# A change to a kernel

A Trainium2 kernel in raw Bass. Each change is traced through the code before it is run; then its result is given, and at the end why.

## The inputs

The reference program's inputs, by name, type and shape:

~~~text
x: float32 [3125, 256]
src: int32 [50000]
dst: int32 [50000]
edge_attr_64: float32 [50000, 64]
edge_weight: float32 [50000]
edge_weight_n2: float32 [50000]
L0_gnn_gamma: float32 [256]
L0_gnn_beta: float32 [256]
L0_gnn_W_in: float32 [256, 256]
L0_gnn_b_in: float32 [256]
L0_gnn_W_out: float32 [256, 256]
L0_gnn_b_out: float32 [256]
L0_gnn_W_x2i: float32 [512, 512]
L0_gnn_b_x2i: float32 [512]
L0_gnn_W_h2h: float32 [256, 512]
L1_gnn_Wl: float32 [3, 256, 256]
L1_gnn_bl: float32 [3, 256]
L1_gnn_Wr: float32 [3, 256, 256]
L1_gnn_We: float32 [3, 256, 64]
L1_gnn_be: float32 [3, 256]
L2_gnn_W_pre: float32 [256, 256]
L2_gnn_b_pre: float32 [256]
L2_gnn_W1: float32 [256, 256]
L2_gnn_b1: float32 [256]
L2_gnn_W2: float32 [256, 256]
L2_gnn_b2: float32 [256]
L2_gnn_W_post: float32 [256, 256]
L2_gnn_b_post: float32 [256]
L3_gnn_W: float32 [256, 256]
L3_gnn_b: float32 [256]
L3_gnn_gamma: float32 [256]
L3_gnn_beta: float32 [256]
~~~

## The kernel

This version passes the check below. Parts that the changes do not touch are left out, as marked.

~~~python
import math
from contextlib import ExitStack
import concourse.bass as bass
from concourse import mybir
F32 = mybir.dt.float32
F16 = mybir.dt.float16
BF16 = mybir.dt.bfloat16
I32 = mybir.dt.int32
U32 = mybir.dt.uint32
ALU = mybir.AluOpType
ACT = mybir.ActivationFunctionType
AX = mybir.AxisListType
P = 125
EPS = 1e-5
WIDE = 4
EC = 8
PIECES = 5
# ... lines 18 to 20 left out
def build_gnn(nc, x, src, dst, edge_attr, edge_w, edge_w2, gamma0, beta0, W_in, b_in, W_out, b_out, W_x2i, b_x2i,
              W_h2h, Wl, bl, Wr, We, be, W_pre, b_pre, W1, b1, W2, b2, W_post, b_post, W3, b3, gamma3, beta3, out):
    N, D = x.shape
    NT = N // P
    E, EA = edge_attr.shape
    EM = E // 128
    TAIL = E - EM * 128
    ET = EM + 1
    CH = -(-ET // EC)
    in_chunk = lambda c: min(EC, ET - EC * c)
    COLS = WIDE * P
    LAYERS = Wl.shape[0]
    RANGES = [(r * WIDE, min(WIDE, NT - r * WIDE)) for r in range(-(-NT // WIDE))]
    NR = len(RANGES)
    ROWS = NT // PIECES
    K0 = 120
    ZERO, REPEAT = 1000, 6
    SLAB = 128 * ZERO * REPEAT
    DUMP = N * N + 2 * N
    LAST = RANGES[-1][1] * P
    TILED = NT * 128
# ... lines 42 to 58 stand in the diff
    STEPS = [(p, r) for p in range(1, 7) for r in range(NR)]
    LAST_OF = {s: m for m, s in enumerate(STEPS)}
    EPI = [(p, r) for p in range(7) for r in range(NR)]
    OUTS = {0: ["O"], 1: ["O"], 2: ["O"], 3: ["O", "O2"], 4: ["O"], 5: ["O", "O2"], 6: []}
    TRS = {0: [], 1: ["T"], 2: ["T"], 3: ["T", "T2"], 4: [], 5: ["T2"], 6: []}
    TR_AT = places(["w%d" % i for i in range(3 * LAYERS)] + [("feat", t) for t in range(NT)]
# ... lines 65 to 77 left out
    with ExitStack() as ctx:
        def sb(name, shape, dt=F32):
            return ctx.enter_context(nc.sbuf_tensor(name, shape, dt))
        def sem(name):
            return ctx.enter_context(nc.semaphore(name))
        psum = ctx.enter_context(nc.psum_tensor("psum", [128, 8, 512], F32))
        FR = sb("FR", [128, 2 * NT * D])
        AR = sb("AR", [128, 2 * NT * D])
        Q = sb("Q", [128, 11000])
        SA = sb("SA", [128, N])
# ... lines 88 to 93 left out
        ident = sb("ident", [128, 128])
        ident16 = sb("ident16", [128, 128], F16)
# ... lines 96 to 99 left out
        Xn = nat(Q[0:P, 0:NT * D])
        Bn = [nat(AR[0:P, i * NT * D:(i + 1) * NT * D]) for i in range(2)]
        feat = [FR[0:P, b * NT * D:(b + 1) * NT * D].bitcast(F16).rearrange("p (t c f) -> p t c f", t=NT, c=2) for b in range(2)]
# ... lines 103 to 150 left out
        peaks_a = tiny(2 * (PEAK_LOADS + 1), 128).rearrange("p (s i) -> p s i", s=2)
        top = tiny(2 * NR)
        low_, most, top1 = tiny(1), tiny(1), tiny(1)
        scale, unscale, power, no_scale = tiny(1, 128), tiny(1, 128), tiny(1, 128), tiny(1, 128)
        unscale0, scale_a, unscale_a, power_a = tiny(1, 128), tiny(1, 128), tiny(1, 128), tiny(1, 128)
# ... lines 156 to 158 left out
        peak_a = tiny(1, 128)
# ... lines 160 to 171 left out
        trp = psum[:, 4:6, 0:512]
# ... lines 173 to 177 left out
        ETP = EC * CH
        cell_f, cell_neg, cell_less, dump, dst_c, free = (carve(ETP) for _ in range(6))
# ... lines 180 to 182 left out
        ded_s = [carve(88) for _ in range(2)]
        w_now = [carve(5).bitcast(BF16) for _ in range(4)]
        upper = carve(64).bitcast(BF16)
        own = carve(1)
        zero_block = SA[:, 0:ZERO]
        weights = SA[:, ZERO:ZERO + 5 * ETP].bitcast(BF16).rearrange("p (t c) -> p t c", c=10)
        hT = lambda t: Q[:, XW + (t % 4) * 2 * P:XW + (t % 4 + 1) * 2 * P].rearrange("p (h n) -> p h n", h=2)
        qo = XW + 8 * P
# ... lines 191 to 202 stand in the diff
        ones = gate[0:P, 0, 0:P]
        attr32 = [Q[:, s * EC * EA:(s + 1) * EC * EA].rearrange("p (k a) -> p k a", k=EC) for s in range(2)]
        attr16 = [Q[:, (2 + s) * EC * EA:(3 + s) * EC * EA].bitcast(F16).rearrange("p (k c a) -> p k c a", k=EC, c=2) for s in range(2)]
# ... lines 206 to 219 stand in the diff
        d_before = lambda t: ded(t // EC)[:, 80 + t % EC:81 + t % EC]
        in_acc = psum[:, 0:2, 0:COLS]
        out_acc = psum[:, 2:4, 0:COLS]
        deg_acc = psum[:, 4, 0:COLS]
        turn = [psum[0:P, 5 + s, :].bitcast(F16).rearrange("p (k c n) -> p k c n", k=WIDE, c=2)[:, :, :, 0:P] for s in range(2)]
        def slot(m, j):
            w = RANGES[STEPS[m][1]][1] * P
# ... lines 227 to 233 stand in the diff
                 "hi_ready lo_ready count_ready step_done turned in_read deg_read out_mm out_added deg_staged "
                 "first_scale gates gate_used mv_ready std_ready norm_ready agr_ready agg_ready piece_used "
# ... lines 236 to 245 stand in the diff
        load_in = [sem(f"load_in{s}") for s in range(PIECES)]
        wide_in = [sem(f"wide_in{s}") for s in range(4)]
        deg_kept = [sem(f"deg_kept{s}") for s in range(2)]
        kept_by = lambda s, sweeps: 16 * sweeps * len(range(s, NR, 2))
        epi_in = [sem(f"epi_in{s}") for s in range(2)]
        in_landed = {0: 16 * ((ET + 1) // 2), 1: 16 * (ET // 2)}
# ... lines 252 to 261 left out
        attr_main = edge_attr[0:EM * 128, :].rearrange("(p t) a -> p t a", p=128)
        by_node = lambda m: m.rearrange("(t p) f -> p t f", p=P)
# ... lines 264 to 300 left out
        def _(sp):
            for a, b in ((src_i, src), (dst_i, dst), (w_e1, edge_w), (w_e2, edge_w2)):
                sp.dma_start(a[:, 0:EM], b[0:EM * 128].rearrange("(p t) -> p t", p=128)).then_inc(S["edges_in"], 16)
                sp.dma_start(a[0:TAIL, EM:ET], b[EM * 128:E].rearrange("(p t) -> p t", p=TAIL), allow_slow_non_contiguous=True).then_inc(S["edges_in"], 16)
            sp.wait_ge(S["zeros"], 1)
# ... lines 306 to 326 stand in the diff
                    sp.dma_start(attr32[c % 2][0:TAIL, n], edge_attr[EM * 128:E, :]).then_inc(attr_in[c % 2], 16)
            for s in range(2):
                sp.wait_ge(landed[s], in_landed[s])
            sp.wait_ge(S["s_ready"], 2)
# ... lines 331 to 345 left out
            def load_epilogue(r):
                t0, nt = RANGES[r]
# ... lines 348 to 416 left out
        def _(pool):
# ... lines 418 to 423 left out
            pool.affine_select(out=upper_f, in_=upper_f, compare_op=ALU.is_gt, fill=0.0,
                               base=0, pattern=[[1, 128]], channel_multiplier=-1).then_inc(S["masks"], 1)
            pool.wait_ge(S["masks"], 3)
            pool.tensor_copy(upper, upper_f).then_inc(S["masks"], 1)
            pool.tensor_copy(ident16[:, :], ident[:, :]).then_inc(S["masks"], 1)
            pool.iota(iota_f, pattern=[[1, N]], base=-(N // 2), channel_multiplier=0, allow_small_or_imprecise_dtypes=True).then_inc(S["iota_ready"], 1)
            pool.wait_ge(S["iota_ready"], 1)
            pool.tensor_copy(iota16, iota_f.rearrange("p (a b) -> p a b", b=NT)).then_inc(S["iota_ready"], 1)
            pool.dma_start(gamma_b, gamma0.unsqueeze(0).to_broadcast([P, D])).then_inc(S["norm_in"], 16)
            pool.dma_start(beta_b, beta0.unsqueeze(0).to_broadcast([P, D])).then_inc(S["norm_in"], 16)
            for i_, v in enumerate((b_pre, b1, b2, b3, gamma3, beta3, be[0], be[1], be[2])):
                pool.dma_start(cols[:, i_, :], v.rearrange("(h p) -> p h", p=128), allow_slow_non_contiguous=True).then_inc(S["ocol"], 16)
            r1 = lambda v: v.unsqueeze(0)
            pool.wait_ge(S["ones_ready"], 2)
            for q in (0, 32, 64):
                row = lambda b: brow[q + b:q + b + 1, 0:D]
# ... lines 440 to 445 stand in the diff
                if k == 0:
                    pool.wait_ge(S["vals_ready"], c + 1)
                if t >= 2:
                    pool.wait_ge(landed[t % 2], 16 * (t // 2))
                pool.indirect_dma_start(out=cell_mat, out_offset=bass.IndirectOffsetOnAxis(ap=at[c % VALS][:, k:k + 1], axis=0),
                                        in_=vals[c % VALS][:, k], in_offset=None, compute_op=ALU.add).then_inc(landed[t % 2], 16)
# ... lines 452 to 459 left out
        def _(act):
            for lo, hi in ((0, K0), (K0, P)):
                act.dma_start(Xn[lo:hi], by_node(x)[lo:hi]).then_inc(S["x_in"], 16)
            for l in range(LAYERS):
                act.dma_start(raw_l[:, l], wv(Wl[l])).then_inc(S["raw_in"], 16)
                act.dma_start(raw_r[:, l], wv(Wr[l])).then_inc(S["raw_in"], 16)
                for q in range(2):
# ... lines 467 to 478 stand in the diff
                act.activation(wt, trp[:, i_ % 2, :].rearrange("p (k n) -> p k n", k=2), ACT.Copy).then_inc(S["tr_read"], 1)
            for l in range(LAYERS):
                act.wait_ge(S["tr_done"], TR_AT["w%d" % (2 * LAYERS + l)])
                act.activation(wE[:, l * D:(l + 1) * D], trp[:, l % 2, 0:D], ACT.Copy).then_inc(S["tr_read"], 1)
            act.wait_ge(S["stat"], 1)
            act.activation(var_b, var_b, ACT.Sqrt, bias=eps[0:P, :]).then_inc(S["stat"], 1)
            act.wait_ge(S["stat"], 3)
            def keep(t):
                act.wait_ge(S["tr_read"], TR_AT["feat", t])
                act.dma_start(hT_d[:, :, t * P:(t + 1) * P].rearrange("h p n -> p h n"), hT(t)).then_inc(hT_out[t % 4], 16)
            for t in range(NT):
                act.wait_ge(S["tr_done"], TR_AT["feat", t])
                if t >= 4:
                    act.wait_ge(hT_out[t % 4], 16 * (t // 4))
                act.activation(hT(t), trp[:, t % 2, 0:2 * P].rearrange("p (h n) -> p h n", h=2), ACT.Copy).then_inc(S["tr_read"], 1)
                if t:
                    keep(t - 1)
                act.wait_ge(S["out_done"], OUT_AT["feat", t])
                act.activation(Bn[0][:, t], outp(t)[:, 0:D], ACT.Copy).then_inc(S["nat_ready"], 1)
                act.activation(Bn[1][:, t], outp(t)[:, D:2 * D], ACT.Copy).then_inc(S["out_read"], 1)
# ... lines 499 to 539 stand in the diff
                    act.wait_ge(S["scale_a_ready"], 1)
                n = in_chunk(c)
                act.activation(attr16[c % 2][:, 0:n, 0], attr32[c % 2][:, 0:n], ACT.Copy, scale=scale_a).then_inc(S["attr_hi"], 1)
            def sums_out(c):
                n = in_chunk(c)
                act.wait_ge(S["sum_done"], EC * c + n)
# ... lines 546 to 556 stand in the diff
                    act.activation(free[:, t:t + 1], d_claim(t), ACT.Relu, bias=1.0, scale=-1.0).then_inc(S["free_ready"], 1)
                    act.wait_ge(S["free_ready"], t + 1)
# ... lines 559 to 566 stand in the diff
            def turned(n):
                r, t = IN_STEPS[n]
                nt, tt = RANGES[r][1], t % WIDE
                act.wait_ge(S["step_done"], n + 1)
                if tt == 0 and n:
                    act.wait_ge(S["out_mm"], r * NR + t // WIDE)
                act.activation(outw[:, 0:nt, :, tt * P:(tt + 1) * P], turn[n % 2][:, 0:nt], ACT.Copy).then_inc(S["turned"], 1)
                if t == NT - 1:
                    c0, w = RANGES[r][0] * P, nt * P
                    act.activation(ain[:, :, c0:c0 + w], in_acc[:, :, 0:w], ACT.Copy, scale=unscale0).then_inc(S["in_read"], 1)
# ... lines 577 to 587 left out
            def epilogue_gates(r):
                t0, nt = RANGES[r]
# ... lines 590 to 624 left out
            def stage(p, r, s, wide):
                t0, nt = RANGES[r]
# ... lines 627 to 685 left out
            def end(wide):
# ... lines 687 to 694 left out
                def normalise(r):
                    t0, nt = RANGES[r]
                    act.wait_ge(S["last_scales"], r + 1)
                    for k in range(nt):
                        act.activation(Xn[:, t0 + k], Xn[:, t0 + k], ACT.Identity, bias=last_shift[r % 2][:, k:k + 1],
                                       scale=last_rstd[r % 2][:, k:k + 1]).then_inc(S["norm_ready"], 1)
# ... lines 701 to 708 left out
        def _(pe):
# ... lines 710 to 747 left out
            for t in range(NT + 1):
                if t < NT:
# ... lines 750 to 755 left out
                    last.then_inc(S["tr_done"], 1)
                if t:
                    u = t - 1
                    pe.wait_ge(S["tr_read"], TR_AT["feat", u])
# ... lines 760 to 763 left out
                    pe.matmul(outp(u), pick[:, 0:1].to_broadcast([96, P]), bias16[:, :], start=False, stop=True).then_inc(S["out_done"], 1)
            pe.wait_ge(S["out_read"], NT)
            pe.wait_ge(S["tr_read"], TR_AT["feat", NT - 1])
            pe.wait_ge(S["peak_ready"], 1)
            for b in range(2):
                last = pe.transpose(trp[0:1, b, 0:128], peak[:, b:b + 1], ident[:, :])
# ... lines 770 to 797 stand in the diff
                if k == 0:
                    pe.wait_ge(S["attr_lo"], c + 1)
# ... lines 800 to 822 stand in the diff
                ws = RANGES[g][1] * P
                pe.wait_ge(S["turned"], r * NT + RANGES[g][0] + RANGES[g][1])
                if i:
                    pe.wait_ge(S["out_added"], i)
                for hh in range(2):
                    f = slice(hh * 128, (hh + 1) * 128)
# ... lines 829 to 908 left out
            def piece(m, j, wide):
                p, r = STEPS[m]
                t0, nt = RANGES[r]
# ... lines 912 to 960 left out
            def transposes(p, r, s, from_):
                t0, nt = RANGES[r]
# ... lines 963 to 967 left out
            def stage(p, r, s, wide):
# ... lines 969 to 974 left out
                if s in OUTS[p]:
                    ag = agg[:, m % 2]
                    bias = None
                    if p <= 3 and s == "O":
# ... lines 979 to 982 left out
                        bias = p - 1
                    elif p == 3:
                        pe.wait_ge(S["tr_read"], TR_AT[p, r, "T2"])
                        ops = [(xT[:, hh], w_fold[:, hh]) for hh in range(2)]
                        bias = "fold"
# ... lines 988 to 990 left out
                    elif s == "O":
                        pe.wait_ge(S["agr_ready"], AGR_AT[p, r])
                        ops = [(ag[:, hh], w_post[:, hh]) for hh in range(2)]
                        bias = "post"
# ... lines 995 to 1046 left out
        def _(dve):
            links, links_at_branch = [0], []
            def link(ins):
                links[0] += 1
                ins.then_inc(S["link_s"], 1)
                dve.wait_ge(S["link_s"], links[0])
# ... lines 1053 to 1079 left out
            link(dve.scalar_tensor_tensor(out=cell_f, in0=src_f, scalar=float(COLS), in1=cell_less, op0=ALU.mult, op1=ALU.add))
            link(dve.scalar_tensor_tensor(out=cell_f, in0=dump, scalar=float(LAST - COLS), in1=cell_f, op0=ALU.mult, op1=ALU.add))
            dve.sem_inc(S["cell_ready"], 1)
            for q in range(4):
                last = dve.tensor_scalar(dump.rearrange("p (t q) -> p t q", q=4)[:, :, q], cell_f.rearrange("p (t q) -> p t q", q=4)[:, :, q],
                                         0.0, float(DUMP + 128 * q), ALU.mult, ALU.add)
# ... lines 1086 to 1092 stand in the diff
                    n = s[0].stop
                    dve.tensor_reduce(peaks_a[0:n, 0, b:b + 1] if s is tail else peaks_w[:, 0, b:b + 1], w_e[s], AX.X, ALU.max)
                    last = dve.tensor_reduce(peaks_a[0:n, 1, b:b + 1] if s is tail else peaks_w[:, 1, b:b + 1], w_e[s], AX.X, ALU.min)
            link(last)
            link(dve.tensor_tensor(peaks_w[:, 0], peaks_w[:, 0], peaks_a[:, 0, 0:2], ALU.max))
            link(dve.tensor_tensor(peaks_w[:, 1], peaks_w[:, 1], peaks_a[:, 1, 0:2], ALU.min))
            link(dve.tensor_scalar(peaks_w[:, 1], peaks_w[:, 1], -1.0, None, ALU.mult))
            link(dve.memset(peaks_a, 0.0))
            for part in range(3):
                for s in (main, tail):
                    for w_e, col in ((w_e1, 3 + part), (w_e2, 6 + part)):
                        last = dve.tensor_copy(weights[s[0], s[1], col], w_e[s])
                link(last)
                if part < 2:
                    for s in (main, tail):
# ... lines 1108 to 1113 stand in the diff
            link(dve.tensor_copy(part16[0], brow[:, :]))
            link(dve.tensor_tensor(rest, brow[:, :], part16[0], ALU.subtract))
            link(dve.tensor_copy(part16[1], rest))
            link(dve.tensor_tensor(rest, rest, part16[1], ALU.subtract))
# ... lines 1118 to 1121 left out
            dve.wait_ge(S["masks"], 5)
            link(dve.tensor_tensor(pick_f, ident[0:96, 0:6], ident[0:96, 32:38], ALU.add))
            dve.tensor_tensor(pick, pick_f, ident[0:96, 64:70], ALU.add).then_inc(S["bias_ready"], 1)
# ... lines 1125 to 1136 left out
            dve.wait_ge(S["tr_done"], 3 * LAYERS)
            dve.tensor_tensor(Bn[1], Xn, Xn, ALU.mult).then_inc(S["ones_ready"], 1)
# ... lines 1139 to 1144 left out
            dve.tensor_scalar(var_b, outp(1)[:, 0:D], 1.0 / N, None, ALU.mult).then_inc(S["stat"], 1)
            dve.wait_ge(S["stat"], 2)
            dve.wait_ge(S["norm_in"], 32)
            link(dve.reciprocal(mean_b, var_b))
            link(dve.tensor_tensor(mean_b, mean_b, gamma_b, ALU.mult))
# ... lines 1150 to 1155 stand in the diff
                for b in range(2):
                    v = Bn[b][:, g * ROWS:(g + 1) * ROWS]
                    dve.tensor_reduce(peaks_f[:, 0, g, b:b + 1], v, AX.XY, ALU.max)
                    last = dve.tensor_reduce(peaks_f[:, 1, g, b:b + 1], v, AX.XY, ALU.min)
# ... lines 1160 to 1162 left out
            dve.tensor_reduce(peak[:, 1:2], peaks_w, AX.XY, ALU.max).then_inc(S["peak_ready"], 1)
            dve.wait_ge(S["tr_done"], TR_AT["peak"])
            dve.tensor_reduce(power2[0:1, :], trp[0:1, 0:2, 0:128], AX.X, ALU.max).then_inc(S["tr_read"], 1)
            dve.wait_ge(S["tr_done"], TR_AT["peak2"])
            dve.tensor_scalar(power2, trp[:, 0, 0:2], 2.0 ** -60, 2.0 ** 60, ALU.max, ALU.min).then_inc(S["tr_read"], 1)
            dve.wait_ge(S["tr_read"], TR_AT["peak2"])
            link(dve.tensor_scalar(power2.bitcast(I32), power2.bitcast(I32), 0x7F800000, None, ALU.bitwise_and))
            link(dve.tensor_scalar(scale0.bitcast(I32), power2.bitcast(I32), -1.0, float(254 << 23), ALU.mult, ALU.add))
            dve.tensor_scalar(unscale0, power2[:, 0:1], power2[:, 1:2], 2.0 ** -14 / ROOM, ALU.mult, ALU.mult)
# ... lines 1172 to 1177 stand in the diff
                dve.wait_ge(S["feat_hi"], n + 1)
                dve.scalar_tensor_tensor(out=feat[b][:, now, 1], in0=Bn[b][:, now], scalar=scale0[0:P, 0:1], in1=feat[b][:, now, 0],
# ... lines 1180 to 1192 stand in the diff
                dve.wait_ge(S["ded_read"], c + 1)
                if c >= VALS:
                    for q in range(2):
                        dve.wait_ge(landed[q], 16 * (EC // 2) * (c - VALS + 1))
                dve.tensor_reduce(vals[s][:, 0:n], ded_s[c % 2][:, 0:9 * n].rearrange("p (k c i) -> p k c i", c=3, i=3), AX.X, ALU.add)
                link(dve.scalar_tensor_tensor(out=hold[:, 0:n], in0=ded_s[c % 2][:, 80:80 + n], scalar=0.5, in1=free[:, now], op0=ALU.is_lt, op1=ALU.mult))
                link(dve.tensor_tensor(go[:, 0:n], hold[:, 0:n], cell_less[:, now], ALU.mult))
                link(dve.tensor_tensor(at[s][:, 0:n], go[:, 0:n], dump[:, now], ALU.add))
                dve.sem_inc(S["vals_ready"], 1)
            def attr_low(c):
                n = in_chunk(c)
                dve.wait_ge(S["attr_hi"], c + 1)
                dve.scalar_tensor_tensor(out=attr16[c % 2][:, 0:n, 1], in0=attr32[c % 2][:, 0:n], scalar=scale_a, in1=attr16[c % 2][:, 0:n, 0],
                                         op0=ALU.mult, op1=ALU.subtract).then_inc(S["attr_lo"], 1)
            def one_hot(t):
# ... lines 1208 to 1248 stand in the diff
                dve.wait_ge(S["out_mm"], i + 1)
                to = aout[:, :, c0:c0 + w]
                if r == 0:
                    dve.tensor_scalar(to, out_acc[:, :, 0:w], unscale0, None, ALU.mult).then_inc(S["out_added"], 1)
                else:
                    dve.wait_ge(S["out_added"], i - NR + 1)
                    dve.scalar_tensor_tensor(out=to, in0=out_acc[:, :, 0:w], scalar=unscale0, in1=to, op0=ALU.mult, op1=ALU.add).then_inc(S["out_added"], 1)
# ... lines 1256 to 1284 left out
            def moments(p, r):
                t0, nt = RANGES[r]
# ... lines 1287 to 1306 left out
            def normal(p, r):
                t0, nt = RANGES[r]
# ... lines 1309 to 1334 left out
            def finish(m):
                p, r = STEPS[m]
                t0, w = RANGES[r][0], RANGES[r][1] * P
# ... lines 1338 to 1348 left out
            def stage(p, r, s, wide):
                t0, nt = RANGES[r]
# ... lines 1351 to 1395 left out
                    dve.tensor_reduce(most[0:1, :], trp[0:1, 0, 0:P], AX.X, ALU.max).then_inc(S["tr_read"], 1)
                    dve.wait_ge(S["tr_done"], TR_AT["M", p, 1])
                    dve.tensor_scalar(power, trp[:, 1, 0:1], 2.0 ** -60, 2.0 ** 60, ALU.max, ALU.min).then_inc(S["tr_read"], 1)
# ... lines 1399 to 1471 left out
~~~

## The check

Each version is built for the chip and then run in the instruction-level simulator with its race detector on. The run must end, and the outputs must be finite and agree with the reference within bounds. A version can fail by a data race, a semaphore race, a deadlock, NaN or inf, wrong values, a read of memory that it has not written, or a refusal by the build. The simulator fills memory that was never written with NaN and refuses most reads of bytes that still belong to an earlier tile.

## Change 1, to the kernel above

~~~diff
--- before.py
+++ after.py
@@ -42,17 +42,16 @@
     CELLS = -(-3 * (DUMP + 512) // SLAB) * SLAB // 3
     cell_mat = nc.dram_tensor("cell_mat", [CELLS, 3], F32, kind="Internal").ap()
     count_mat = nc.dram_tensor("count_mat", [1, TILED * N], F16, kind="Internal").ap()
-    cell_rows = nc.dram_tensor("cell_rows", [EC * CH, 128], F32, kind="Internal").ap()
     h_d = nc.dram_tensor("h_d", [N, D], F32, kind="Internal").ap()
     hT_d = nc.dram_tensor("hT_d", [2, 128, N], F32, kind="Internal").ap()
     deg_d = nc.dram_tensor("deg_d", [1, N], F32, kind="Internal").ap()
-    LAG_C = 6
-    LAG = EC * LAG_C
-    VALS = 6
+    VALS = 14
+    HALF = round(N * N / 2 / 4096)
+    ROUND = 1.5 * 2.0 ** 23
     AHEAD = EC + 4
     PEAK_LOADS = 13
     PEAK_TILES = EM // PEAK_LOADS
-    PEAK_SLOT, SCALE_SLOT = 37, 38
+    EARLY = 7
     IN_STEPS = [(r, t) for r in range(NR) for t in range(NT)]
     NS = len(IN_STEPS)
     GROUPS = [(r, g) for r in range(NR) for g in range(NR)]
@@ -191,12 +190,14 @@
         GAP = NT + 1
         iota16 = Q[:, qo:qo + P * GAP // 2].bitcast(F16).rearrange("p (a b) -> p a b", b=GAP)[:, :, 0:NT]
         qe = qo + P * GAP // 2
+        pieces = Q[:, qe + EC * 128:qe + EC * 128 + 512].bitcast(F16).rearrange("p (c b n) -> p c b n", c=2, b=4)
+        pick_hi = Q[:, qe + EC * 128 + 512:qe + EC * 128 + 576].bitcast(F16)
         src_i, dst_i = (Q[:, qe + i * ETP:qe + (i + 1) * ETP].bitcast(I32) for i in range(2))
         w_e1, w_e2, src_f = (Q[:, qe + i * ETP:qe + (i + 1) * ETP] for i in range(2, 5))
         iota_f = FR[:, 0:N]
         upper_f = FR[:, 3200:3328]
         gamma_b, beta_b, mean_b, var_b = (FR[0:P, 4000 + i * D:4000 + (i + 1) * D] for i in range(4))
-        cellT_s = FR[:, 6000:6512].rearrange("p (b n) -> p b n", b=4)
+        upper_half = FR[:, 6000:6512]
         raw_l = AR[:, NT * D:NT * D + LAYERS * 512].rearrange("p (l h n) -> p l h n", l=LAYERS, h=2)
         raw_r = AR[:, NT * D + LAYERS * 512:NT * D + 2 * LAYERS * 512].rearrange("p (l h n) -> p l h n", l=LAYERS, h=2)
         raw_e = AR[:, NT * D + 2 * LAYERS * 512:NT * D + 2 * LAYERS * 512 + LAYERS * 256].rearrange("p (l h n) -> p l h n", l=LAYERS, h=2)
@@ -206,14 +207,22 @@
         before = [Q[:, qe + s * EC * 64:qe + (s + 1) * EC * 64].bitcast(BF16).rearrange("p (k n) -> p k n", k=EC) for s in range(2)]
         OH = NT * (P + 1) // 2
         onehot = [AR[:, s * OH:(s + 1) * OH].bitcast(F16).rearrange("p (a b) -> p a b", b=P + 1)[:, :, 0:P] for s in range(3)]
-        peak_buf = [AR[:, s * PEAK_TILES * EA:(s + 1) * PEAK_TILES * EA] for s in range(2)]
+        peak_buf = [FR[:, 6600 + s * PEAK_TILES * EA:6600 + (s + 1) * PEAK_TILES * EA] for s in range(2)]
         ao = 3 * OH
-        rows = [AR[:, ao + s * 10 * 128:ao + (s + 1) * 10 * 128].rearrange("p (k n) -> p k n", k=10) for s in range(2)]
-        ao += 20 * 128
-        same = [AR[:, ao + s * EC * 192:ao + (s + 1) * EC * 192].bitcast(BF16).rearrange("p (k j n) -> p k j n", k=EC, j=3) for s in range(3)]
-        ao += 3 * EC * 192
+        SAME = EC * 256 + 128
+        same = [AR[:, ao + s * SAME:ao + (s + 1) * SAME].bitcast(BF16) for s in range(3)]
+        ao += 3 * SAME
+        def pairs(u, v):
+            a = 256 + (u % EC) * 512 + (v % 3 - u % 3) * 128
+            return same[u // EC % 3][:, a:a + 128]
+        def all_pairs(u):
+            a = 256 + (u % EC) * 512 - (u % 3) * 128
+            return same[u // EC % 3][:, a:a + 384]
+        own_pairs = lambda c, n: same[c % 3][:, 256:256 + EC * 512].rearrange("p (k n) -> p k n", n=512)[:, 0:n, 0:128]
+        rows = psum[:, 6, 0:384]
         apart = [AR[:, ao + s * 192:ao + (s + 1) * 192].bitcast(BF16) for s in range(2)]
-        attr_acc = [psum[:, b, 0:nt * P] for b, (_, nt) in enumerate(RANGES)]
+        attr_acc = [psum[:, b, 0:nt * P] for b, (_, nt) in enumerate(RANGES[:-1])]
+        attr_end = psum[:, 7, 384:384 + LAST]
         ded = lambda c: psum[:, 7, (c % 2) * 128:(c % 2) * 128 + 128]
         d_sum = lambda t: ded(t // EC)[:, (t % EC) * 9:(t % EC) * 9 + 9]
         d_claim = lambda t: ded(t // EC)[:, 72 + t % EC:73 + t % EC]
@@ -227,7 +236,7 @@
             return ring[:, j * ROWS * COLS // 2:(j + 1) * ROWS * COLS // 2].bitcast(F16)[:, 0:ROWS * w].rearrange("p (t n) -> p t n", t=ROWS)
         def wide_slot(n, w):
             return ring[:, (n % 4) * 3 * COLS:(n % 4) * 3 * COLS + 3 * w]
-        names = ("rows_clear norm_in bias_in zeros zeroed edges_in x_in w_in raw_in masks mask_step iota_ready prep cell_ready cells_turned cells_out "
+        names = ("rows_ready norm_in bias_in zeros zeroed edges_in x_in w_in raw_in masks mask_step iota_ready prep cell_ready pieces_step pieces_ready "
                  "ones_ready stat bias_ready tr_done tr_read out_done out_read nat_ready w_step ocol be_done be_ready "
                  "hT_kept h_kept feat_hi feat_split peak_ready scale0_ready peak_a_ready scale_a_ready peak_read "
                  "abs_done eq_done before_done claim_done free_ready w_ready sum_done ded_read vals_ready attr_hi attr_lo onehot_ready attr_done s_ready "
@@ -236,10 +245,10 @@
                  "link_s flag_ready scale_ready wE_ready max_ready split_hi split_lo w2_in deg_in row_in row_root row_ready "
                  "deg_nat_in root_ready dinv_ready edge_flags wide_deg outT_ready fin_ready last_scales y_stored").split()
         S = {n: sem(n) for n in names}
-        rows_in = [sem(f"rows_in{s}") for s in range(2)]
         hT_out = [sem(f"hT_out{s}") for s in range(4)]
         peak_in = [sem(f"peak_in{s}") for s in range(2)]
         attr_in = [sem(f"attr_in{s}") for s in range(2)]
+        early_in = [sem(f"early_in{s}") for s in range(2)]
         landed = [sem(f"landed{s}") for s in range(2)]
         cells_in = [sem(f"cells_in{s}") for s in range(3)]
         count_stored = [sem(f"count_stored{s}") for s in range(4)]
@@ -306,21 +315,8 @@
             for j in range(3 * CELLS // SLAB):
                 sp.dma_start(flat_cells[j * SLAB:(j + 1) * SLAB].rearrange("(p k a) -> p k a", p=128, k=REPEAT),
                              zero_block.unsqueeze(1).to_broadcast([128, REPEAT, ZERO])).then_inc(S["zeroed"], 16)
-            sp.wait_ge(S["feat_split"], 2 * PIECES)
-            for i in range(PEAK_LOADS):
-                if i >= 2:
-                    sp.wait_ge(S["peak_read"], i - 1)
-                sp.dma_start(peak_buf[i % 2].rearrange("p (t a) -> p t a", a=EA), attr_main[:, i * PEAK_TILES:(i + 1) * PEAK_TILES, :]).then_inc(peak_in[i % 2], 16)
-            sp.wait_ge(S["peak_read"], PEAK_LOADS - 1)
-            sp.dma_start(peak_buf[PEAK_LOADS % 2][0:TAIL, 0:EA], edge_attr[EM * 128:E, :]).then_inc(peak_in[PEAK_LOADS % 2], 16)
-            for lo, hi in ((0, K0), (K0, P)):
-                sp.dma_start(by_node(h_d)[lo:hi], Xn[lo:hi]).then_inc(S["h_kept"], 16)
-            sp.wait_ge(S["h_kept"], 32)
-            for c in range(CH):
-                if c >= 2:
-                    sp.wait_ge(S["attr_lo"], c - 1)
-                else:
-                    sp.wait_ge(S["scale_a_ready"], 1)
+            for c in range(EARLY, CH):
+                sp.wait_ge(S["attr_lo"], c - 1)
                 n = min(EC, EM - EC * c)
                 sp.dma_start(attr32[c % 2][:, 0:n], attr_main[:, EC * c:EC * c + n, :]).then_inc(attr_in[c % 2], 16)
                 if n < EC:
@@ -440,6 +436,24 @@
                 for a, v in ((row(0), b_in), (brow[q:q + 1, D:2 * D], b_out), (brow[q + 1:q + 2, :], b_x2i),
                              (row(2), bl[0]), (row(3), bl[1]), (row(4), bl[2]), (row(5), b_post)):
                     pool.dma_start(a, r1(v)).then_inc(S["bias_in"], 16)
+            def load_peaks(i):
+                pool.dma_start(peak_buf[i % 2].rearrange("p (t a) -> p t a", a=EA), attr_main[:, i * PEAK_TILES:(i + 1) * PEAK_TILES, :]).then_inc(peak_in[i % 2], 16)
+            for i in range(2):
+                load_peaks(i)
+            pool.wait_ge(S["stat"], 3)
+            for lo, hi in ((0, K0), (K0, P)):
+                pool.dma_start(by_node(h_d)[lo:hi], Xn[lo:hi]).then_inc(S["h_kept"], 16)
+            for i in range(2, PEAK_LOADS):
+                pool.wait_ge(S["peak_read"], i - 1)
+                load_peaks(i)
+            pool.wait_ge(S["peak_read"], PEAK_LOADS - 1)
+            pool.dma_start(peak_buf[PEAK_LOADS % 2][0:TAIL, 0:EA], edge_attr[EM * 128:E, :]).then_inc(peak_in[PEAK_LOADS % 2], 16)
+            pool.wait_ge(S["h_kept"], 32)
+            pool.wait_ge(S["tr_done"], TR_AT["feat", NT - 1])
+            for c in range(EARLY):
+                if c >= 2:
+                    pool.wait_ge(S["attr_lo"], c - 1)
+                pool.dma_start(attr32[c % 2], attr_main[:, EC * c:EC * c + EC, :]).then_inc(early_in[c % 2], 16)
             pool.wait_ge(S["zeroed"], 16 * (3 * CELLS // SLAB))
             for t in range(ET):
                 c, k = divmod(t, EC)
@@ -467,12 +481,6 @@
                     act.dma_start(raw_e[:, l, :, q * EA:(q + 1) * EA], wv(We[l])).then_inc(S["raw_in"], 16)
             for a, w in ((w_io[:, :, 0:D], W_in), (w_io[:, :, D:2 * D], W_out), (w_x2i, W_x2i), (w_h2h, W_h2h)):
                 act.dma_start(a, wv(w)).then_inc(S["w_in"], 16)
-            act.wait_ge(S["cell_ready"], 2)
-            act.activation(cellT_s[:, 0:3], psum[:, 0, 0:3 * 128].rearrange("p (b n) -> p b n", b=3), ACT.Copy).then_inc(S["cells_turned"], 1)
-            act.activation(cellT_s[0:ET - 384, 3], psum[0:ET - 384, 0, 384:512], ACT.Copy).then_inc(S["cells_turned"], 1)
-            act.wait_ge(S["cells_turned"], 2)
-            act.dma_start(cell_rows[0:384, :].rearrange("(b p) n -> p b n", p=128), cellT_s[:, 0:3]).then_inc(S["cells_out"], 16)
-            act.dma_start(cell_rows[384:ET, :], cellT_s[0:ET - 384, 3]).then_inc(S["cells_out"], 16)
             for i_ in range(2 * LAYERS):
                 act.wait_ge(S["tr_done"], TR_AT["w%d" % i_])
                 wt = (w_lT if i_ < LAYERS else w_rT)[i_ % LAYERS]
@@ -499,41 +507,31 @@
             keep(NT - 1)
             act.wait_ge(S["scale0_ready"], 1)
             act.wait_ge(S["iota_ready"], 2)
-            act.wait_ge(S["cells_out"], 32)
             for n in range(2 * PIECES):
                 b, g = divmod(n, PIECES)
                 now = slice(g * ROWS, (g + 1) * ROWS)
+                if n == PIECES:
+                    act.wait_ge(S["peak_read"], PEAK_LOADS + 1)
                 act.activation(feat[b][:, now, 0], Bn[b][:, now], ACT.Copy, scale=scale0[0:P, 0:1]).then_inc(S["feat_hi"], 1)
             act.wait_ge(S["feat_split"], 2 * PIECES)
-            def load_rows(c):
-                if c >= 2:
-                    act.wait_ge(S["abs_done"], EC * (c - 1))
-                a, b = max(EC * c - 1, 0), min(EC * c + EC + 1, ET)
-                i_ = a - (EC * c - 1)
-                act.dma_start(rows[c % 2][:, i_:i_ + b - a], cell_rows[a:b, :].unsqueeze(0).to_broadcast([128, b - a, 128])).then_inc(rows_in[c % 2], 16)
-            for c in range(2):
-                load_rows(c)
             def distance(t):
-                c, k = divmod(t, EC)
-                if k == 0:
-                    act.wait_ge(rows_in[c % 2], 16 * (c // 2 + 1))
+                act.wait_ge(S["rows_ready"], min(max(t + 2, 3), ET))
                 if t >= 2:
                     act.wait_ge(S["eq_done"], t - 1)
-                act.activation(apart[t % 2].rearrange("p (j n) -> p j n", j=3), rows[c % 2][:, k:k + 3], ACT.Abs,
-                               bias=cell_neg[:, t:t + 1]).then_inc(S["abs_done"], 1)
-                if k == 1 and 0 <= c + 1 < CH and c:
-                    load_rows(c + 1)
+                act.activation(apart[t % 2], rows, ACT.Abs, bias=cell_neg[:, t:t + 1]).then_inc(S["abs_done"], 1)
             def equal(t):
-                c, k = divmod(t, EC)
                 act.wait_ge(S["abs_done"], t + 1)
-                act.activation(same[c % 3][:, k], apart[t % 2].rearrange("p (j n) -> p j n", j=3), ACT.Relu, bias=1.0, scale=-1.0).then_inc(S["eq_done"], 1)
+                act.activation(all_pairs(t), apart[t % 2], ACT.Relu, bias=1.0, scale=-1.0).then_inc(S["eq_done"], 1)
             def step_equal(t):
                 if t + 1 < ET:
                     distance(t + 1)
                 if t < ET:
                     equal(t)
             def attr_hi(c):
-                act.wait_ge(attr_in[c % 2], 16 * (c // 2 + 1) + (16 if c == CH - 1 else 0))
+                if c < EARLY:
+                    act.wait_ge(early_in[c % 2], 16 * (c // 2 + 1))
+                else:
+                    act.wait_ge(attr_in[c % 2], 16 * len(range(EARLY + (c - EARLY) % 2, c + 1, 2)) + (16 if c == CH - 1 else 0))
                 if c >= 2:
                     act.wait_ge(S["attr_done"], EC * (c - 1))
                 if c == 0:
@@ -546,11 +544,12 @@
                 if c >= 2:
                     act.wait_ge(S["vals_ready"], c - 1)
                 act.activation(ded_s[c % 2], ded(c)[:, 0:88], ACT.Copy).then_inc(S["ded_read"], 1)
-            act.wait_ge(S["rows_clear"], 1)
+            act.wait_ge(S["feat_split"], 2 * PIECES)
+            attr_hi(0)
             distance(0)
             for t in range(AHEAD):
                 step_equal(t)
-            for t in range(ET + LAG):
+            for t in range(EC * CH + 1):
                 c, k = divmod(t, EC)
                 if t < ET:
                     act.wait_ge(S["claim_done"], t + 1)
@@ -559,8 +558,8 @@
                     act.activation(w_now[t % 4][:, 0:9], weights[:, t, 0:9], ACT.Copy, scale=free[:, t:t + 1]).then_inc(S["w_ready"], 1)
                 if k == 0 and 1 <= c <= CH:
                     sums_out(c - 1)
-                if k == 3 and 0 <= c + 1 - LAG_C < CH:
-                    attr_hi(c + 1 - LAG_C)
+                if k == 3 and c + 1 < CH:
+                    attr_hi(c + 1)
                 step_equal(t + AHEAD)
             act.wait_ge(S["attr_done"], ET)
             act.activation(SA[:, 0:4 * COLS].rearrange("p (b n) -> p b n", b=4), psum[:, 0:4, 0:COLS], ACT.Copy, scale=unscale_a).then_inc(S["s_ready"], 1)
@@ -770,28 +769,30 @@
             last.then_inc(S["tr_done"], 1)
             pe.wait_ge(S["tr_read"], TR_AT["peak"])
             pe.matmul(trp[:, 0, 0:2], ident[0:1, 0:1].to_broadcast([1, 128]), power2[0:1, :], start=True, stop=True).then_inc(S["tr_done"], 1)
+            pe.wait_ge(S["tr_read"], TR_AT["peak2"])
+            pe.wait_ge(S["peak_a_ready"], 1)
+            pe.transpose(trp[0:1, 0, 0:128], peak_a, ident[:, :]).then_inc(S["tr_done"], 1)
+            pe.wait_ge(S["tr_read"], TR_AT["peak_a"])
+            pe.matmul(trp[:, 1, 0:1], ident[0:1, 0:1].to_broadcast([1, 128]), power_a[0:1, :], start=True, stop=True).then_inc(S["tr_done"], 1)
             def claim(t):
                 if t == 0:
                     pe.wait_ge(S["eq_done"], 1)
                     pe.wait_ge(S["be_ready"], 1)
-                    pe.matmul(d_claim(0), same[0][:, 0, 1], weights[:, 0, 1:2], start=True, stop=True, skip_group_check=True).then_inc(S["claim_done"], 1)
+                    pe.matmul(d_claim(0), pairs(0, 0), weights[:, 0, 1:2], start=True, stop=True, skip_group_check=True).then_inc(S["claim_done"], 1)
                     return
                 u = t - 1
                 pe.wait_ge(S["w_ready"], t)
-                pe.matmul(d_claim(t), same[u // EC % 3][:, u % EC, 2], w_now[u % 4][:, 0:1], start=True, stop=True, skip_group_check=True).then_inc(S["claim_done"], 1)
+                pe.matmul(d_claim(t), pairs(u, t), w_now[u % 4][:, 0:1], start=True, stop=True, skip_group_check=True).then_inc(S["claim_done"], 1)
             def sums(t):
                 c, k = divmod(t, EC)
-                pe.wait_ge(S["w_ready"], t + 1)
                 if k == 0:
                     pe.wait_ge(S["before_done"], c + 1)
-                    if c:
-                        pe.wait_ge(S["ded_read"], c)
                 two = t + 1 < ET
-                pe.matmul(d_sum(t), same[c % 3][:, k, 1], w_now[t % 4][:, 0:9], start=True, stop=not two, skip_group_check=True)
+                pe.matmul(d_sum(t), pairs(t, t), w_now[t % 4][:, 0:9], start=True, stop=not two, skip_group_check=True)
                 if two:
                     v = t + 1
                     pe.wait_ge(S["eq_done"], v + 1)
-                    pe.matmul(d_sum(t), same[v // EC % 3][:, v % EC, 0], weights[:, v, 0:9], start=False, stop=True, skip_group_check=True)
+                    pe.matmul(d_sum(t), pairs(v, t), weights[:, v, 0:9], start=False, stop=True, skip_group_check=True)
                 pe.matmul(d_before(t), before[c % 2][:, k], w_now[t % 4][:, 0:1], start=True, stop=True, skip_group_check=True).then_inc(S["sum_done"], 1)
             def attributes(t):
                 c, k = divmod(t, EC)
@@ -800,23 +801,38 @@
                 pe.wait_ge(S["onehot_ready"], t + 1)
                 own_attr = attr16[c % 2][:, k].rearrange("p c a -> p (c a)")
                 for a, (t0, nt) in zip(attr_acc, RANGES):
-                    last = pe.matmul(a, own_attr, onehot[t % 3][:, t0:t0 + nt], start=t == 0, stop=t == ET - 1, skip_group_check=True)
-                last.then_inc(S["attr_done"], 1)
-            for t in range(ET + LAG):
-                if t == SCALE_SLOT + 1:
-                    pe.wait_ge(S["tr_read"], TR_AT["peak2"])
-                    pe.wait_ge(S["peak_a_ready"], 1)
-                    pe.transpose(trp[0:1, 0, 0:128], peak_a, ident[:, :]).then_inc(S["tr_done"], 1)
-                    pe.wait_ge(S["tr_read"], TR_AT["peak_a"])
-                    pe.matmul(trp[:, 1, 0:1], ident[0:1, 0:1].to_broadcast([1, 128]), power_a[0:1, :], start=True, stop=True).then_inc(S["tr_done"], 1)
-                if 1 <= t <= ET:
-                    sums(t - 1)
+                    pe.matmul(a, own_attr, onehot[t % 3][:, t0:t0 + nt], start=t == 0, stop=t == ET - 1, skip_group_check=True)
+            def attributes_end(t):
+                c, k = divmod(t, EC)
+                t0, nt = RANGES[-1]
+                pe.matmul(attr_end, attr16[c % 2][:, k].rearrange("p c a -> p (c a)"), onehot[t % 3][:, t0:t0 + nt],
+                          start=t == 0, stop=t == ET - 1, skip_group_check=True).then_inc(S["attr_done"], 1)
+            def row(r):
+                b, q = divmod(r, 128)
+                n = min(128, ET - 128 * b)
+                if r >= 3:
+                    pe.wait_ge(S["abs_done"], r - 1)
+                for c, one in enumerate((pick_hi, ident16)):
+                    last = pe.matmul(rows[:, (r % 3) * 128:(r % 3 + 1) * 128], one[0:n, q:q + 1].to_broadcast([n, 128]), pieces[0:n, c, b],
+                                     start=c == 0, stop=c == 1, skip_group_check=True)
+                last.then_inc(S["rows_ready"], 1)
+            pe.wait_ge(S["pieces_ready"], 1)
+            pe.wait_ge(S["tr_read"], TR_AT["peak_a2"])
+            for r in range(AHEAD + 2):
+                row(r)
+            for t in range(ET + 1):
+                if t:
+                    u = t - 1
+                    pe.wait_ge(S["w_ready"], t)
+                    if u % EC == 0 and u:
+                        pe.wait_ge(S["ded_read"], u // EC)
+                    attributes_end(u)
+                    sums(u)
+                if t + AHEAD + 2 < ET:
+                    row(t + AHEAD + 2)
                 if t < ET:
                     claim(t)
-                if t == LAG:
-                    pe.wait_ge(S["tr_read"], TR_AT["peak_a2"])
-                if t >= LAG:
-                    attributes(t - LAG)
+                    attributes(t)
             def out_part(i):
                 r, g = GROUPS[i]
                 t0, nt = RANGES[r]
@@ -1086,7 +1102,7 @@
             link(last)
             link(dve.tensor_scalar(dump, dump, own, None, ALU.add))
             link(dve.tensor_tensor(cell_less, cell_f, dump, ALU.subtract))
-            link(dve.tensor_scalar(cell_neg, cell_f, -1.0, None, ALU.mult))
+            link(dve.tensor_scalar(cell_neg, cell_f, -1.0, float(HALF * 4096), ALU.mult, ALU.add))
             link(dve.tensor_scalar(dst_c, dst_c, float(-(N // 2)), None, ALU.add))
             for b, w_e in enumerate((w_e1, w_e2)):
                 for s in (main, tail):
@@ -1108,6 +1124,20 @@
                         for w_e, col in ((w_e1, 3 + part), (w_e2, 6 + part)):
                             last = dve.tensor_tensor(w_e[s], w_e[s], weights[s[0], s[1], col], ALU.subtract)
                     link(last)
+            dve.wait_ge(S["cell_ready"], 2)
+            dve.wait_ge(S["masks"], 5)
+            blocks = (slice(0, 128), slice(0, 384)), (slice(0, ET - 384), slice(384, 512))
+            turned_cells, flat_pieces = psum[:, 0, :], pieces.rearrange("p c b n -> p c (b n)")
+            for s in blocks:
+                last = dve.tensor_scalar(upper_half[s], turned_cells[s], 1.0 / 4096, ROUND, ALU.mult, ALU.add)
+            link(last)
+            for s in blocks:
+                last = dve.tensor_scalar(upper_half[s], upper_half[s], ROUND, None, ALU.subtract)
+            link(last)
+            for s in blocks:
+                dve.tensor_scalar(flat_pieces[s[0], 0, s[1]], upper_half[s], float(HALF), None, ALU.subtract)
+                dve.scalar_tensor_tensor(out=flat_pieces[s[0], 1, s[1]], in0=upper_half[s], scalar=-4096.0, in1=turned_cells[s], op0=ALU.mult, op1=ALU.add)
+            dve.tensor_scalar(pick_hi, ident16[:, :], 4096.0, None, ALU.mult).then_inc(S["pieces_ready"], 1)
             dve.wait_ge(S["bias_in"], 16 * 21)
             part16 = [AR[0:96, k * D:(k + 1) * D].bitcast(BF16) for k in range(3)]
             rest, pick_f = AR[0:96, 3 * D:5 * D], AR[0:96, 5 * D:5 * D + 6]
@@ -1150,6 +1180,15 @@
             link(dve.tensor_tensor(Xn, Xn, over(mean_b), ALU.mult))
             dve.tensor_tensor(Xn, Xn, over(beta_b), ALU.add).then_inc(S["stat"], 1)
             dve.wait_ge(S["stat"], 3)
+            for i in range(PEAK_LOADS + 1):
+                dve.wait_ge(peak_in[i % 2], 16 * (i // 2 + 1))
+                n, v = (128, peak_buf[i % 2]) if i < PEAK_LOADS else (TAIL, peak_buf[i % 2][0:TAIL, 0:EA])
+                dve.tensor_reduce(peaks_a[0:n, 0, i:i + 1], v, AX.X, ALU.max)
+                last = dve.tensor_reduce(peaks_a[0:n, 1, i:i + 1], v, AX.X, ALU.min)
+                last.then_inc(S["peak_read"], 1)
+            dve.wait_ge(S["peak_read"], PEAK_LOADS + 1)
+            link(dve.tensor_scalar(peaks_a[:, 1], peaks_a[:, 1], -1.0, None, ALU.mult))
+            dve.tensor_reduce(peak_a, peaks_a, AX.XY, ALU.max).then_inc(S["peak_a_ready"], 1)
             for g in range(PIECES):
                 dve.wait_ge(S["nat_ready"], NAT_AT["feat", (g + 1) * ROWS - 1])
                 dve.wait_ge(S["out_read"], (g + 1) * ROWS)
@@ -1172,6 +1211,16 @@
             dve.tensor_scalar(scale0[:, 0:1], scale0[:, 0:1], 2.0 ** 14, None, ALU.mult)
             link(dve.tensor_scalar(scale0[:, 1:2], scale0[:, 1:2], ROOM, None, ALU.mult))
             dve.sem_inc(S["scale0_ready"], 1)
+            dve.wait_ge(S["tr_done"], TR_AT["peak_a"])
+            dve.tensor_reduce(power_a[0:1, :], trp[0:1, 0, 0:128], AX.X, ALU.max).then_inc(S["tr_read"], 1)
+            dve.wait_ge(S["tr_done"], TR_AT["peak_a2"])
+            dve.tensor_scalar(power_a, trp[:, 1, 0:1], 2.0 ** -60, 2.0 ** 60, ALU.max, ALU.min).then_inc(S["tr_read"], 1)
+            dve.wait_ge(S["tr_read"], TR_AT["peak_a2"])
+            link(dve.tensor_scalar(power_a.bitcast(I32), power_a.bitcast(I32), 0x7F800000, None, ALU.bitwise_and))
+            link(dve.tensor_scalar(scale_a.bitcast(I32), power_a.bitcast(I32), -1.0, float(254 << 23), ALU.mult, ALU.add))
+            dve.tensor_scalar(unscale_a, power_a, 2.0 ** -14, None, ALU.mult)
+            link(dve.tensor_scalar(scale_a, scale_a, 2.0 ** 14, None, ALU.mult))
+            dve.sem_inc(S["scale_a_ready"], 1)
             for n in range(2 * PIECES):
                 b, g = divmod(n, PIECES)
                 now = slice(g * ROWS, (g + 1) * ROWS)
@@ -1180,13 +1229,12 @@
                                          op0=ALU.mult, op1=ALU.subtract).then_inc(S["feat_split"], 1)
             dve.wait_ge(S["feat_split"], 2 * PIECES)
             dve.wait_ge(S["iota_ready"], 2)
-            dve.memset(rows[0][:, 0], 0.0).then_inc(S["rows_clear"], 1)
             def earlier(c):
                 n = in_chunk(c)
                 dve.wait_ge(S["eq_done"], EC * c + n)
                 if c >= 2:
                     dve.wait_ge(S["sum_done"], EC * (c - 1))
-                dve.tensor_tensor(before[c % 2][:, 0:n], same[c % 3][:, 0:n, 1], upper.unsqueeze(1).to_broadcast([128, n, 128]), ALU.mult).then_inc(S["before_done"], 1)
+                dve.tensor_tensor(before[c % 2][:, 0:n], own_pairs(c, n), upper.unsqueeze(1).to_broadcast([128, n, 128]), ALU.mult).then_inc(S["before_done"], 1)
             def values(c):
                 n, s = in_chunk(c), c % VALS
                 now = slice(EC * c, EC * c + n)
@@ -1208,41 +1256,21 @@
                 if t >= 3:
                     dve.wait_ge(S["attr_done"], t - 2)
                 dve.tensor_scalar(onehot[t % 3], iota16, dst_c[:, t:t + 1], None, ALU.is_equal).then_inc(S["onehot_ready"], 1)
+            attr_low(0)
             earlier(0)
-            for t in range(ET + LAG + EC):
+            for t in range(EC * CH + EC):
                 c, k = divmod(t, EC)
-                if LAG <= t < LAG + ET:
-                    one_hot(t - LAG)
+                if t < ET:
+                    one_hot(t)
                 if k == 7 and c + 1 < CH:
                     earlier(c + 1)
-                if k == 4 and 0 <= c + 1 - LAG_C < CH:
-                    attr_low(c + 1 - LAG_C)
+                if k == 4 and c + 1 < CH:
+                    attr_low(c + 1)
                 if k == 5 and 1 <= c <= CH:
                     values(c - 1)
-                if t == PEAK_SLOT:
-                    for i in range(PEAK_LOADS + 1):
-                        dve.wait_ge(peak_in[i % 2], 16 * (i // 2 + 1))
-                        n, v = (128, peak_buf[i % 2]) if i < PEAK_LOADS else (TAIL, peak_buf[i % 2][0:TAIL, 0:EA])
-                        dve.tensor_reduce(peaks_a[0:n, 0, i:i + 1], v, AX.X, ALU.max)
-                        last = dve.tensor_reduce(peaks_a[0:n, 1, i:i + 1], v, AX.X, ALU.min)
-                        last.then_inc(S["peak_read"], 1)
-                    dve.wait_ge(S["peak_read"], PEAK_LOADS + 1)
-                    link(dve.tensor_scalar(peaks_a[:, 1], peaks_a[:, 1], -1.0, None, ALU.mult))
-                    dve.tensor_reduce(peak_a, peaks_a, AX.XY, ALU.max).then_inc(S["peak_a_ready"], 1)
-                if t == SCALE_SLOT:
-                    dve.wait_ge(S["tr_done"], TR_AT["peak_a"])
-                    dve.tensor_reduce(power_a[0:1, :], trp[0:1, 0, 0:128], AX.X, ALU.max).then_inc(S["tr_read"], 1)
-                    dve.wait_ge(S["tr_done"], TR_AT["peak_a2"])
-                    dve.tensor_scalar(power_a, trp[:, 1, 0:1], 2.0 ** -60, 2.0 ** 60, ALU.max, ALU.min).then_inc(S["tr_read"], 1)
-                    dve.wait_ge(S["tr_read"], TR_AT["peak_a2"])
-                    link(dve.tensor_scalar(power_a.bitcast(I32), power_a.bitcast(I32), 0x7F800000, None, ALU.bitwise_and))
-                    link(dve.tensor_scalar(scale_a.bitcast(I32), power_a.bitcast(I32), -1.0, float(254 << 23), ALU.mult, ALU.add))
-                    dve.tensor_scalar(unscale_a, power_a, 2.0 ** -14, None, ALU.mult)
-                    link(dve.tensor_scalar(scale_a, scale_a, 2.0 ** 14, None, ALU.mult))
-                    dve.sem_inc(S["scale_a_ready"], 1)
             dve.wait_ge(S["attr_done"], ET)
             dve.tensor_scalar(SA[:, 4 * COLS:6 * COLS].rearrange("p (b n) -> p b n", b=2), psum[:, 4:6, 0:COLS], unscale_a, None, ALU.mult)
-            dve.tensor_scalar(SA[:, 6 * COLS:N], psum[:, 6, 0:N - 6 * COLS], unscale_a, None, ALU.mult).then_inc(S["s_ready"], 1)
+            dve.tensor_scalar(SA[:, 6 * COLS:N], attr_end, unscale_a, None, ALU.mult).then_inc(S["s_ready"], 1)
             def added(i):
                 r, g = GROUPS[i]
                 c0, w = RANGES[g][0] * P, RANGES[g][1] * P
~~~

### Trace

1. Hunks in order.
 - Constants: `cell_rows` and LAG dropped; VALS 6→14; HALF, ROUND, EARLY=7 added.
 - Q: `pieces`, `pick_hi`. FR: `upper_half` replaces `cellT_s`, and `peak_buf` moves here from AR.
 - AR: `same` gets a 512-wide pitch per tile. `rows` becomes PSUM bank 6, columns 0:384. The last attribute range becomes `attr_end`, bank 7, columns 384 on.
 - Semaphores: `rows_ready`, `pieces_step`, `pieces_ready`, `early_in` in; `rows_in`, `cells_turned`, `cells_out`, `rows_clear` out.
 - SP: attribute loads only from chunk 7. Pool: peak loads, `h_d` store, chunks 0 to 6.
 - ACT: cell-row staging gone; `distance` reads PSUM; `attr_hi` is no longer lagged.
 - PE: the peak_a transposes move before the loop; `row`, `attributes`, `attributes_end` are new or split.
 - DVE: `cell_neg` offset, `pieces`, early peaks and scale, no lag; final read from `attr_end`.

2. Sizes. `NT*P` with last range read as `6 * COLS:N` gives seven ranges; NT is a multiple of 5, so NT=25, N=3125, LAST=125. `ET - 384` and 13 peak loads fit ET=391, EM=390, PEAK_TILES=30, EA=64 (an illustrative count consistent with the code), so CH=49. `attr_end` ends at 384+125=509, inside bank 7.

3. Q and FR. P*GAP//2 is 1625. `pieces` sits at qe+1024 to qe+1536 and `pick_hi` up to qe+1600. `before` ends at qe+1024. The overlapped `w_e1`, `w_e2` and `src_f` lie at qe+784 to qe+1960: `w_e1` and `w_e2` are last read by the weight split, closed by `link(last)` before the new block, and `src_f` by the linked `cell_f` computation before that. FR: `peak_buf` is 6600 to 10440, inside feat[1] (6400 up); ACT waits `S["peak_read"], PEAK_LOADS + 1` at n == PIECES. `upper_half` at 6000 to 6512 is consumed before `scale0_ready`, which gates feat. Tenants declared in omitted lines cannot be checked.

4. Arithmetic of the rows. HALF=1192; `upper_half` is round(x/4096), at most about 2384, so the high piece is within about 1192 and the low piece within 2048, both exact in fp16. 4096*hi + lo = x − HALF*4096, and `cell_neg` is HALF*4096 − x. The sum is zero exactly for equal cells. The padding values of cell_f are set in lines left out.

5. Is `same` indexed consistently? `all_pairs(u)` starts at 256+512k−128(u%3), width 384. k=0 with u%3=2 starts at 0; k=7 with u%3=0 ends at 4224 of 4352. The block for v is at 256+512k+128(v%3−u%3), which is `pairs(u, v)`. Neighbours: u%3=0 ends at +384, the next starts at +384; no overlap. `own_pairs` ends at 4352. AR total: 4725+6528+384=11637 of 12800.

6. Row ring in bank 6. distance(0) waits for rows_ready 3, distance(1) for 3, distance(20) for 22, distance(390) for 391. row(3) waits abs_done 2, row(20) waits 19. distance(r−1) cannot start before row(r) is complete, and row(r) waits through distance(r−2), so PE and ACT never touch bank 6 together. Each row pair, start=True then start=False, is adjacent and nothing else accumulates in that bank.

7. Could the schedule deadlock? PE prologue issues rows 0 to 13; row(13) needs abs_done 12. ACT's prologue reaches distance(12), needing rows_ready 14. At iteration t PE issues row(t+14), needing abs_done t+13, which ACT gave in iteration t−1; ACT's distance(t+13) then needs rows_ready t+15. DVE `earlier(1)` at t=7 needs eq_done 16, reached in ACT's t=3. Tile ring reuse at u=24 comes after claim_done 13, well past the reads of chunk 0. No cycle.

8. Attribute loads. Pool's c=2 waits attr_lo 1, c=6 waits 5; `values` blocks only from c=14, so pool reaches its scatters. attr32 lies over Xn, and `h_kept` 32 plus `tr_done` of the last feature transpose precede the load. SP c=7 waits attr_lo 6. ACT's count is 16 for c=7, 16 for c=8, and 16*21+16 for c=48. Peak loads: load i waits peak_read i−1, and the tail waits 13−1=12, which covers i=11, the prior tenant of buffer 1. These close.

9. Bank 7 by timing. After `claim(t)` PE works on banks 0 to 5, then waits `S["w_ready"]`, which follows ACT's read of d_claim. At u=8 it waits ded_read 1 before `attributes_end(8)`. The final DVE read follows `values(48)`, whose ded_read 49 follows the last sum. So no engine pair meets in bank 7.

10. Bank 7 by accumulation bits. `attr_end` is one group open from t=0 to t=390: `start=t == 0, stop=t == ET - 1`. In the same bank each iteration issues `d_claim`, `d_sum` and `d_before` matmuls with `start=True`. Does a start at columns 0:256 disturb columns 384:509? The Trainium skill's PSUM page states that `first_mm` clears the written bits of the whole 2 KiB bank over the quadrants written, not only the addressed columns, and that a later matmul without it overwrites where the bit is clear.

11. By hand, in PE order. t=0: claim(0) with start, attributes(0). t=1: attributes_end(0) with start=True sets the bits of 384:509. Then sums(0): `d_sum(0)` start=True on 128 output partitions, all four quadrants, clears every bit of bank 7; d_before(0) and claim(1) clear again. t=2: attributes_end(1) has start=False, meets clear bits, and overwrites tile 0's contribution. At u=200 the same. At u=390 the product of the last tile alone is left. PE program order makes this certain; `skip_group_check=True` silences the group check on these matmuls, and no hardware error arises.

12. Other groups. The two d_sum matmuls are adjacent with no start between them, so they accumulate. attr_acc holds six ranges in banks 0 to 5, one group each; the peak_a transposes into trp (banks 4 and 5) finish before the loop through `TR_AT["peak_a2"]`. They are unaffected. The earlier layout kept the seventh range alone in bank 6, without this conflict.

13. Consequence. DVE copies `attr_end` scaled into `SA[:, 6 * COLS:N]`, the attribute sums of the last 125 nodes. These hold at most the final tile's 80 edges instead of all edges. The data are finite and wrong, and the summed edge attributes feed the layers of those nodes.

14. Weighing. Memory overlaps, counts, the row ring and the PSUM timing close in the printed lines; omitted tenants and padding values stay unseen. The certain fault is the open `attr_end` group sharing bank 7 with repeated starts. The forecast is completion with finite but incorrect values.

Verdict before the run: it gives wrong values (chance of passing: 8 in 100).

### Result

The version failed with a data race.

~~~text
RaceCondition: Single-core race (core 0)
WRITE(Q) without proper synchronization with prior op READ(Q) that updates hT_out0 to 112, but this WRITE only waited on hT_out0 >= 96. The prior op is SDMA packets on HWDGE queue of Activation (qActDynamicHW) engines 0,1,2,3,4,5,6,7,8,9,10,11,12,13,14,15 (#42 on engine 0).
Prior Instruction I-6594 : ACT DMACopy wait:S[tr_read]>=34 out=[dt.float32@hT_d_set+3000:[[3125, 128], [400000, 2], [1, 125]]] in=[dt.float32@Q_set+6400:[[11000, 128], [125, 2], [1, 125]]] queue=qActDynamicHW mode=Copy oob_is_err=True cce_op=AluOpType.bypass single_packet=False ant_dge_precooked=True  update:S[hT_out0]+=16
Current Instruction I-37957 : DVE TensorScalarPtr wait:S[hi_ready]>=2 out=[dt.float16@Q_set+12000:[[22000, 125], [1, 1000]]] in=[dt.float32@Q_set+1501:[[11000, 125], [1, 2], [3, 500]], dt.float32@small_set+250:[[412, 125], [1, 1]], dt.float16@Q_set+11000:[[22000, 125], [1, 1000]]] op0=AluOpType.mult reverse0=False op1=AluOpType.subtract reverse1=False apply_transpose=False is_tensor_scalar_addr=False is_scalar_tensor_tensor=True is_tensor_tensor_scan=False negate_second_output=False  update:S[lo_ready]++1
~~~

## Trying a fix

The prior instruction is the store in `keep(24)`: it reads `hT(24)`, Q words 6400 to 6649, and raises `hT_out0` to 112. The current DVE write at float16 offset 12000 covers words 6000 to 6499, yet only 96 is known, from the wait `16 * (t // 4)` at t=24. Nobody printed waits for the last store of a slot. Before the change, `load_rows` issued later copies on ACT's queue and `distance` waited for `rows_in`; a later packet's write in a ring follows an earlier packet's read, so those waits likely covered the stores. Deleting `load_rows` took that order away. A repair must supply it for all four slots, whose final counts are 112, 96, 96 and 96. ACT, directly after `keep(NT - 1)`, precedes every later tenant.

~~~diff
--- before.py
+++ after.py
@@ -506,4 +506,6 @@
                 act.activation(Bn[1][:, t], outp(t)[:, D:2 * D], ACT.Copy).then_inc(S["out_read"], 1)
             keep(NT - 1)
+            for s in range(4):
+                act.wait_ge(hT_out[s], 16 * len(range(s, NT, 4)))
             act.wait_ge(S["scale0_ready"], 1)
             act.wait_ge(S["iota_ready"], 2)
~~~

ACT now sees every `hT_out` at its final count before it feeds the split, and the later `hi_ready` chain carries that order to DVE. The stores need nothing after them, so no cycle arises. The heavier risk is the fault of trace steps 10 and 11: `attr_end` stays open in bank 7 while other matmuls start groups there. The race may have hidden wrong values, and a left-out line may have leaned on the same deleted copies. Chance of passing: 45 in 100.

The patched version gave wrong values.

~~~text
output 0 (3125, 256): relative error 6.258e-02 (under 2e-2 is asked for); farthest at (3109, 79): 0.5853040814399719 for 2.469299793243408
~~~

### A second try, on top of the first

The first try closed the race; the fault it hid now shows, as trace steps 10 and 11 foresaw. The farthest element is row 3109, one of nodes 3000 to 3124, the range that `attr_end` serves. That group stays open in bank 7 from t=0 to 390, while `claim` and `sums` start groups in columns 0 to 215 of the same bank. Each start clears the bits of the whole bank, so `attributes_end` overwrites and only tile 390 remains. Banks 0 to 6 are taken, and a start in bank 6 would do the same. A repair that leaves `attr_end` open in bank 7 must keep that bank free of starts after `attributes_end(0)`, yet give each `ded` group a fresh value. Hence ACT zeroes both halves before `claim(0)` and each half after its copy, and PE waits before using the bank again.

~~~diff
--- before.py
+++ after.py
@@ -547,5 +547,10 @@
                     act.wait_ge(S["vals_ready"], c - 1)
                 act.activation(ded_s[c % 2], ded(c)[:, 0:88], ACT.Copy).then_inc(S["ded_read"], 1)
+                if c + 1 < CH:
+                    act.wait_ge(S["ded_read"], c + 1)
+                    act.activation(ded(c)[:, 0:88], ident[:, 0:88], ACT.Copy, scale=0.0).then_inc(S["pieces_step"], 1)
             act.wait_ge(S["feat_split"], 2 * PIECES)
+            for c in range(2):
+                act.activation(ded(c), ident[:, :], ACT.Copy, scale=0.0).then_inc(S["pieces_step"], 1)
             attr_hi(0)
             distance(0)
@@ -780,4 +785,5 @@
                 if t == 0:
                     pe.wait_ge(S["eq_done"], 1)
+                    pe.wait_ge(S["pieces_step"], 2)
                     pe.wait_ge(S["be_ready"], 1)
                     pe.matmul(d_claim(0), pairs(0, 0), weights[:, 0, 1:2], start=True, stop=True, skip_group_check=True).then_inc(S["claim_done"], 1)
@@ -785,5 +791,5 @@
                 u = t - 1
                 pe.wait_ge(S["w_ready"], t)
-                pe.matmul(d_claim(t), pairs(u, t), w_now[u % 4][:, 0:1], start=True, stop=True, skip_group_check=True).then_inc(S["claim_done"], 1)
+                pe.matmul(d_claim(t), pairs(u, t), w_now[u % 4][:, 0:1], start=False, stop=True, skip_group_check=True).then_inc(S["claim_done"], 1)
             def sums(t):
                 c, k = divmod(t, EC)
@@ -791,10 +797,10 @@
                     pe.wait_ge(S["before_done"], c + 1)
                 two = t + 1 < ET
-                pe.matmul(d_sum(t), pairs(t, t), w_now[t % 4][:, 0:9], start=True, stop=not two, skip_group_check=True)
+                pe.matmul(d_sum(t), pairs(t, t), w_now[t % 4][:, 0:9], start=False, stop=not two, skip_group_check=True)
                 if two:
                     v = t + 1
                     pe.wait_ge(S["eq_done"], v + 1)
                     pe.matmul(d_sum(t), pairs(v, t), weights[:, v, 0:9], start=False, stop=True, skip_group_check=True)
-                pe.matmul(d_before(t), before[c % 2][:, k], w_now[t % 4][:, 0:1], start=True, stop=True, skip_group_check=True).then_inc(S["sum_done"], 1)
+                pe.matmul(d_before(t), before[c % 2][:, k], w_now[t % 4][:, 0:1], start=False, stop=True, skip_group_check=True).then_inc(S["sum_done"], 1)
             def attributes(t):
                 c, k = divmod(t, EC)
@@ -828,5 +834,5 @@
                     pe.wait_ge(S["w_ready"], t)
                     if u % EC == 0 and u:
-                        pe.wait_ge(S["ded_read"], u // EC)
+                        pe.wait_ge(S["pieces_step"], u // EC + 2)
                     attributes_end(u)
                     sums(u)
~~~

Adding to zero and overwriting a clear element agree, so every `ded` group is right whatever its bits, and `attr_end` keeps its bits. `pieces_step` reaches 2 before `claim(0)` and u // EC + 2 at each chunk; of PE, ACT needs only work already issued, so no cycle forms. The last chunk skips its zeroing, which keeps ACT off bank 7 during DVE's final read. The risks are an unseen bank tenant and how the simulator treats engine writes beside an open group. Chance of passing: 80 in 100.

The patched version passed the check.

The second run confirms both parts: no race is reported, and the values agree. The patched version was not run on a chip. The patch cures both faults, but it orders more than it needs: the start at t=0 already makes the first zeroing unnecessary, and the half zeroed after chunk 47 is never used again. "precedes every later tenant" rests on left-out lines.

## Why change 1 failed

For a later compute write, the source of a store on ACT's queue is free only when a wait covers the store's own last count, or when something ordered behind its reads is waited for. Before the change, the row loads that it removed gave the second kind: ACT issued them on the same queue after `keep(24)`, and `distance` waited for `rows_in`. The shapes suggest 16 engines for both DMAs, so this cover was probably sound on a chip too.

On a chip nothing printed orders the pair, and the DMA page of the Trainium skill leaves only the completion semaphore. The whole edge loop lies between them, so harm is improbable but not excluded.

The second fault rests on the PSUM page of the Trainium skill: a start clears the written bits of its bank over the quadrants it writes, and a later matmul without one overwrites there. While a group is open, no other matmul may therefore start in its bank over the quadrants that it uses. The first matmul of each other group there must find either a clear bit or a zero, and ScalarE can supply the zero without touching the bits. Before the change the last range had bank 6 to itself.

The trace in hindsight. Step 1 lists `rows_in` as out and "cell-row staging gone", but no later step lists what those waits had ordered besides their own data. Steps 3 and 8 looked at Q only for `pieces`, `pick_hi`, `before`, the overlapped `w_e1`, `w_e2` and `src_f`, and `attr32`; no step visited `keep`. Step 8's waits do cover `attr32`, which lies over Xn, below the `hT` slots, but no step asked when those slots are free.

Steps 10, 11 and 13 hold: once the race was mended, the run gave finite, wrong values, farthest off at a node of the last range. Step 14 is false where it says that memory overlaps close in the printed lines, since the reuse of the `hT` slots was never examined. Its forecast that the run completes failed for the version as changed, because the race stopped it first; its wrong values showed one run later. The patched version has neither fault: it waits for all four slots, and in the edge loop only `claim(0)` and `attributes_end(0)` still start a group in bank 7.

To carry over. When a change removes DMAs and their waits from a queue, list the earlier DMAs on that queue whose own last increment no wait covers before their source bytes are reused, and find what now orders that reuse.
